# A change to a kernel

A Trainium2 kernel in raw Bass for eight cores. Each change is traced through the code before it is run; then its result is given, and at the end why.

## The inputs

From the reference program:

~~~python
kernel_name = 'mk_cond_resid_d1_seqx_r4_a0b8fd'
_drawn_inputs = setup_inputs
def setup_inputs(seed: int=0):
    np.random.seed(seed)
    _w = jnp.asarray
    def _rec_inputs():
        import jax
        import jax.numpy as jnp
        _rk = jax.random.key(seed)
        x = -0.000125 + 0.9999 * jax.random.normal(jax.random.fold_in(_rk, 1), (32, 256, 256), jnp.float32)
        _lenS = 256 - jax.random.randint(jax.random.fold_in(_rk, 7), (32,), 0, max(1, 256 // 4) + 1, jnp.int32)
        _lenS2 = 256 - jax.random.randint(jax.random.fold_in(_rk, 8), (32,), 0, max(1, 256 // 4) + 1, jnp.int32)
        cond_1024 = -0.00493535 + 1.00056 * jax.random.normal(jax.random.fold_in(_rk, 11), (32, 256), jnp.float32)
        return (x, cond_1024)
    x, cond_1024 = _rec_inputs()
    def _L0_cond_setup():
        import jax, jax.numpy as jnp
        import numpy as np
        import math
        N, T, D, H = (64, 128, 256, 256)
        key = jax.random.key(seed)
        k1, k2, k3, k4 = jax.random.split(key, 4)
        x = jax.random.normal(k1, (N, T, D), dtype=jnp.float32)
        h0 = jax.random.normal(k2, (N, H), dtype=jnp.float32)
        Wx = jax.random.normal(k3, (D, 4 * H), dtype=jnp.float32) / math.sqrt(D)
        Wh = jax.random.normal(k4, (H, 4 * H), dtype=jnp.float32) / math.sqrt(H)
        b = jnp.zeros((4 * H,), dtype=jnp.float32)
        return {'x': x, 'h0': h0, 'Wx': Wx, 'Wh': Wh, 'b': b}
    _L0_cond_all = _L0_cond_setup()
    _L0_cond_in = {k: v for k, v in _L0_cond_all.items() if k in ('Wx', 'Wh', 'b')}
    del _L0_cond_all
    return {'x': x, 'cond_1024': cond_1024, 'L0_cond_Wx': _L0_cond_in['Wx'], 'L0_cond_Wh': _L0_cond_in['Wh'], 'L0_cond_b': _L0_cond_in['b']}
def setup_inputs(seed=0):
    import zlib
    import numpy as np
    out = dict(_drawn_inputs(seed))
    spreads = {'L0_cond_b': (0.0, 0.1)}
    factors = {'cond_1024': 4.679}
    for name, (base, spread) in spreads.items():
        noise = np.random.default_rng([zlib.crc32(name.encode()), seed]).standard_normal(out[name].shape)
        drawn = base * np.exp(spread * noise) if base else spread * noise
        out[name] = jnp.asarray(drawn.astype(out[name].dtype))
    for name, factor in factors.items():
        out[name] = (out[name] * factor).astype(out[name].dtype)
    return out
~~~

## The kernel

This version passes the check below.

~~~python
from contextlib import ExitStack, contextmanager
import concourse.bass as bass
from concourse import mybir
F32 = mybir.dt.float32
F16 = mybir.dt.float16
BF16 = mybir.dt.bfloat16
F32R = mybir.dt.float32r
I32 = mybir.dt.int32
ACT = mybir.ActivationFunctionType
ALU = mybir.AluOpType
AX_X = mybir.AxisListType.X
CORES = 8
P = 128
B, T, D, H = 32, 256, 256, 256
GATES = 4
ROWS = B // CORES
SEGMENTS = 16
SEG_LEN = T // SEGMENTS
COLS = SEGMENTS * ROWS
BLOCKS = H // P
REGIONS = GATES * BLOCKS
GATE_I, GATE_F, GATE_O, GATE_G = range(GATES)
ORDER = tuple((gate, m) for m in range(BLOCKS) for gate in (GATE_I, GATE_F, GATE_G)) + ((GATE_O, 0), (GATE_O, 1))
R_IFG = (range(0, 3), range(3, 6))
R_O = range(6, 8)
PARTS = 3
HALF = SEG_LEN // 2
BANKS = 8
GATE_BANKS = 3
TILE_BANKS = BANKS - GATE_BANKS
BANK = 512
WARM_ENTRY = 8
WARM_UP = 20
BRIDGE = (3, 8)
TOP_BANK = 1
H_SCALE = 2.0 ** 14
W_TOP = 2.0 ** 14
W_LEAST = 2.0 ** -20
EXPONENT = 0x7F800000
TOLERANCE = 2.0 ** -19
DELTA_LIMIT = 2.0 ** -10 * H_SCALE
DELTA_CHUNK = 4
DELTA_CHUNKS = SEG_LEN // DELTA_CHUNK
PLAN = [(HALF, SEG_LEN), (0, 3 * SEG_LEN // 4), (0, 0), (0, 0)]
GENERAL = [(0, 0)] * SEGMENTS
COARSE_STEP, DIRECT_STEP, DELTA_STEP, GENERAL_STEP = range(4)
class Step:
    def __init__(self, t, sweep, place, kind, opens, last):
        self.t, self.sweep, self.place = t, sweep, place
        self.kind = kind
        self.coarse = kind == COARSE_STEP
        self.opens = opens
        self.last = last
        self.fresh = False
        self.h_count = 0
        self.hat_count = 0
        self.hat_needed = 0
def steps_of(plan, t0, sweep0, general):
    flat = [(n, place) for n, (first, _) in enumerate(plan) for place in range(first, SEG_LEN)]
    steps = []
    for at, (n, place) in enumerate(flat):
        kind = GENERAL_STEP if general else COARSE_STEP if place < plan[n][1] else DELTA_STEP
        if kind == DELTA_STEP and steps[-1].coarse:
            kind = DIRECT_STEP
        steps.append(Step(t0 + at, sweep0 + n, place, kind, place == plan[n][0] and sweep0 + n > 0, n == len(plan) - 1))
    for step, after in zip(steps, steps[1:]):
        step.fresh = after.kind in (COARSE_STEP, DIRECT_STEP)
    return steps
MAIN = steps_of(PLAN, 0, 0, False)
REST = steps_of(GENERAL, len(MAIN), len(PLAN), True)
LAST_SWEEP = len(PLAN) - 1
EXACT = [s for s in MAIN + REST if not s.fresh]
for number, s in enumerate(EXACT):
    s.h_count = number + 1
HATS = [s for s in MAIN if not s.fresh and s.sweep < LAST_SWEEP]
for number, s in enumerate(HATS):
    s.hat_count = number + 1
for s in MAIN:
    s.hat_needed = max([u.hat_count for u in HATS if u.place == s.place and u.sweep < s.sweep], default=0)
FULL_FROM = {next(s.t for s in MAIN if not s.coarse): REGIONS,
             next(s.t for s in MAIN if not s.coarse and s.place < HALF): 2 * REGIONS}
WLO_PIECES = 8
WLO_AT = 4
W_PIECES = 2 * BLOCKS
CUT_BY_DVE = 2
COARSE, FULL = ([(half, r, full) for half in (1, 0) for r in range(REGIONS)] for full in (False, True))
TILES = COARSE + FULL
NUMBER = [(FULL if full else COARSE).index((half, r, full)) + 1 for half, r, full in TILES]
PRODUCTS = [(tile, kind, k) for tile in range(REGIONS, len(TILES)) for kind in (("hi", "lo", "cross") if TILES[tile][2] else ("hi",))
            for k in range(BLOCKS)]
STEP_PRODUCTS = [0,0]+[4]*4+[7]*9+[6]*5+[3]
assert sum(STEP_PRODUCTS) == len(PRODUCTS)
def products_of(t):
    before = sum(STEP_PRODUCTS[:t])
    return PRODUCTS[before:before + STEP_PRODUCTS[t]] if t < len(STEP_PRODUCTS) else []
def tiles_done(t, full):
    return [tile for tile, kind, k in (products_of(t - 1) if t > 0 else [])
            if TILES[tile][2] == full and k == BLOCKS - 1 and kind == ("cross" if full else "hi")]
WHOLE, FEW, REST_OF_HALF = slice(0, HALF), slice(0, HALF // 2), slice(HALF // 2, HALF)
COPIES = {"act": [(0, WHOLE), (1, WHOLE), (4, FEW), (2, WHOLE), (5, FEW), (7, FEW), (6, REST_OF_HALF), (5, REST_OF_HALF), (3, REST_OF_HALF)],
          "dve": [(3, FEW), (6, FEW), (7, REST_OF_HALF), (4, REST_OF_HALF)]}
FIRST_PRODUCTS = [(0, tile) for tile in range(5)] + [(1, 0), (1, 1), (1, 2), (0, 5), (1, 3), (0, 6), (1, 4), (0, 7), (1, 5), (1, 6), (1, 7)]
LATER_COARSE = [tile for tile in range(REGIONS, len(TILES)) if not TILES[tile][2]]
for tile in LATER_COARSE:
    COPIES["act" if NUMBER[tile] % 2 else "dve"].append((tile, WHOLE))
COARSE_FROM = {1: (range(REGIONS), FEW), HALF // 2: (range(REGIONS), REST_OF_HALF), HALF: (LATER_COARSE, WHOLE)}
STORE_ENDS = (4, 8, 12, 14, 15, 16)
def lstm_residual(nc, x, h0, Wx, Wh, bias, eye, out):
    ctx = ExitStack()
    with ctx:
        def sb(name, shape, dt=F32):
            return ctx.enter_context(nc.sbuf_tensor(name, shape, dt))
        def sem(name):
            return ctx.enter_context(nc.semaphore(name))
        wx_raw = sb("wx_raw", [P, BLOCKS, REGIONS, P])
        wx_hi = sb("wx_hi", [P, BLOCKS, REGIONS, P], F32R)
        wx_lo = sb("wx_lo", [P, BLOCKS, REGIONS, P], F32R)
        wh_raw = sb("wh_raw", [P, BLOCKS, REGIONS, P])
        wh_hi = sb("wh_hi", [P, BLOCKS, REGIONS, P], F16)
        wh_lo = sb("wh_lo", [P, BLOCKS, REGIONS, P], F16)
        bias_sb = sb("bias_sb", [P, REGIONS])
        eye_sb = sb("eye_sb", [P, P])
        eye_scaled = sb("eye_scaled", [P, P], F32R)
        eye_coarse = sb("eye_coarse", [P, P], BF16)
        w_max_of = sb("w_max_of", [P, W_PIECES + 1])
        w_max = sb("w_max", [P, 1])
        row_pow2 = sb("row_pow2", [P, 1])
        top_pow2 = sb("top_pow2", [1, 1])
        w_pow2 = sb("w_pow2", [P, 1])
        w_inv = sb("w_inv", [P, 1])
        w_scale = sb("w_scale", [P, 1])
        w_unscale = sb("w_unscale", [P, 1])
        full_scale = sb("full_scale", [P, 1])
        un_scale = sb("un_scale", [P, 1])
        h0_sb = sb("h0_sb", [P, BLOCKS * ROWS])
        h0_scaled = sb("h0_scaled", [P, BLOCKS * ROWS])
        h0_rest = sb("h0_rest", [P, BLOCKS * ROWS])
        h0_parts = sb("h0_parts", [P, PARTS, BLOCKS * ROWS], BF16)
        x_sb = sb("x_sb", [P, SEG_LEN, BLOCKS, COLS])
        x_hi = sb("x_hi", [P, BLOCKS, SEG_LEN, COLS], F32R)
        x_lo = sb("x_lo", [P, BLOCKS, SEG_LEN, COLS], F32R)
        xw_coarse = sb("xw_coarse", [P, SEG_LEN, REGIONS, COLS], F16)
        xw_hi = sb("xw_hi", [P, SEG_LEN, REGIONS, COLS], F32R)
        xw_lo = sb("xw_lo", [P, SEG_LEN, REGIONS, COLS], F32R)
        y_sb = sb("y_sb", [P, SEG_LEN, BLOCKS, COLS])
        h_hi = sb("h_hi", [P, BLOCKS, ROWS + COLS], F16)
        h_lo = sb("h_lo", [P, BLOCKS, ROWS + COLS], F16)
        h_hat = sb("h_hat", [P, SEG_LEN, BLOCKS, ROWS + COLS], F16)
        delta = sb("delta", [P, SEG_LEN, BLOCKS, ROWS + COLS], F16)
        c = sb("c", [P, BLOCKS, ROWS + COLS])
        h_f32 = [sb(f"h_f32_{s}", [P, SEG_LEN, BLOCKS, COLS]) for s in range(2)]
        sig_if = sb("sig_if", [P, BLOCKS, 2, COLS])
        prod = sb("prod", [P, BLOCKS, 2, COLS])
        tanh_g = sb("tanh_g", [P, BLOCKS, COLS])
        sig_o = sb("sig_o", [P, BLOCKS, COLS])
        tanh_c = sb("tanh_c", [P, BLOCKS, COLS])
        c_before = sb("c_before", [P, BLOCKS, COLS])
        apart = sb("apart", [P, 2, BLOCKS, COLS - ROWS])
        delta_max = sb("delta_max", [P, DELTA_CHUNKS])
        agrees = sb("agrees", [P, 2 * BLOCKS * (COLS - ROWS) + DELTA_CHUNKS])
        below = sb("below", [P, 2, BLOCKS, COLS - ROWS])
        all_agree = sb("all_agree", [P, 1], BF16)
        ones = sb("ones", [P, BANK], BF16)
        verdict = sb("verdict", [1, 1], I32)
        table = sb("table", [1, 1])
        psum = ctx.enter_context(nc.psum_tensor("psum", [P, BANKS, BANK], F32))
        s_wx = [sem(f"wx{k}_loaded") for k in range(BLOCKS)]
        s_wh = [[sem(f"wh{k}{part}_loaded") for part in range(2)] for k in range(BLOCKS)]
        s_x = [sem(f"x{half}_loaded") for half in range(2)]
        s_bias = sem("bias_loaded")
        s_small = sem("h0_loaded")
        s_eye_in = sem("eye_loaded")
        s_ones = sem("ones_ready")
        s_zero = sem("states_zeroed")
        s_wmax = sem("w_max_ready")
        s_row = sem("row_powers_in_one_row")
        s_row_max = sem("largest_row_power_ready")
        s_all_max = sem("largest_power_in_all_rows")
        s_scale = sem("scale_steps")
        s_eye_coarse = sem("eye_coarse_ready")
        s_eye = sem("eye_scaled_ready")
        s_wxhi = {e: sem(f"wx_hi_by_{e}") for e in ("dve", "act")}
        s_wxlo = sem("wx_lo_ready")
        s_whi = {e: sem(f"wh_hi_by_{e}") for e in ("dve", "act")}
        s_wlo = sem("wh_lo_ready")
        s_h0 = sem("h0_split_steps")
        s_xhi = [[sem(f"x_hi{half}{k}_ready") for k in range(BLOCKS)] for half in range(2)]
        s_xlo = [sem(f"x_lo{half}_ready") for half in range(2)]
        s_coarse_tile = sem("coarse_projection_in_psum")
        s_coarse = {e: sem(f"xw_coarse_by_{e}") for e in COPIES}
        s_tile = sem("projection_in_psum")
        s_xwhi = sem("xw_hi_ready")
        s_xwlo = sem("xw_lo_ready")
        s_ifg = [sem(f"ifg{m}_in_psum") for m in range(BLOCKS)]
        s_o = sem("o_in_psum")
        s_tanh_g = [sem(f"tanh_g{m}_ready") for m in range(BLOCKS)]
        s_sig_if = [sem(f"sig_if{m}_ready") for m in range(BLOCKS)]
        s_sig_o = sem("sig_o_ready")
        s_tanh_c = [sem(f"tanh_c{m}_ready") for m in range(BLOCKS)]
        s_prod = [sem(f"prod{m}_ready") for m in range(BLOCKS)]
        s_c = [sem(f"c{m}_ready") for m in range(BLOCKS)]
        s_hi = [sem(f"h_or_delta{m}_ready") for m in range(BLOCKS)]
        s_hat = sem("h_hat_renewed")
        s_h = [sem(f"h_f32_{m}_ready") for m in range(BLOCKS)]
        s_lo = [sem(f"h_lo{m}_ready") for m in range(BLOCKS)]
        s_before = sem("c_before_ready")
        s_y = sem("y_ready")
        s_stored = sem("y_stored")
        s_delta_max = sem("largest_delta_ready")
        s_check = sem("comparison_steps")
        s_count = sem("agreeing_partitions_counted")
        s_verdict = sem("verdict_ready")
        block = ctx.enter_context(nc.Block())
        N_STORES = len(STORE_ENDS)
        def own(tile, m):
            return tile[:, m, ROWS:ROWS + COLS]
        def agrees_of(part):
            size = BLOCKS * (COLS - ROWS)
            return agrees[:, part * size:(part + 1) * size].rearrange("p (m c) -> p m c", m=BLOCKS)
        def gate_psum(bank):
            return psum[:, bank, 0:3 * COLS]
        def tile_psum(tile):
            bank = tile if tile < REGIONS else GATE_BANKS + tile % TILE_BANKS
            return psum[:, bank].rearrange("p (l c) -> p l c", c=COLS)
        def coarse_copied(engine, tiles, part):
            for by, copies in COPIES.items():
                counts = [n + 1 for n, (tile, piece) in enumerate(copies) if tile in tiles and piece.start < part.stop and part.start < piece.stop]
                if counts:
                    engine.wait_ge(s_coarse[by], counts[-1])
        def coarse_copy(tile, part):
            half, r, full = TILES[tile]
            return xw_coarse[:, places(half), r][:, part], tile_psum(tile)[:, part]
        def full_copied(engine, count):
            engine.wait_ge(s_xwlo, count)
        def places(half):
            return slice(half * HALF, (half + 1) * HALF)
        def gate_blocks(part):
            return slice(part * REGIONS // 2, (part + 1) * REGIONS // 2)
        opened = {}
        @contextmanager
        def general_path(engine, name):
            opened[name] = nc.cur_bb
            engine.br("main_" + name)
            with nc.body("general_" + name, valid_engines=[engine.engine]):
                yield
                engine.br("agreed_" + name)
            nc.switch_bb("main_" + name)
        def leave_if_agreed(engine, name):
            engine.wait_ge(s_verdict, 1)
            agreeing = engine.alloc_register("agreeing")
            engine.reg_load(agreeing, verdict[0:1, 0:1])
            engine.br_lt(agreeing, P, on_true="general_" + name, on_false="agreed_" + name)
            nc.switch_bb("agreed_" + name, parent=opened[name])
        @block.sync
        def _(sp):
            def store_all(y_before, stores_before):
                start = 0
                for end in STORE_ENDS:
                    sp.wait_ge(s_y, y_before + end)
                    sp.dma_start(out[:, start:end], y_sb[:, start:end]).then_inc(s_stored, 16)
                    start = end
                sp.wait_ge(s_stored, 16 * (stores_before + N_STORES))
            with general_path(sp, "sp"):
                store_all(SEG_LEN, N_STORES)
            sp.dma_start(wx_raw[:, 0], Wx[:, 0]).then_inc(s_wx[0], 16)
            sp.dma_start(x_sb[:, places(1)], x[:, places(1)]).then_inc(s_x[1], 16)
            sp.dma_start(wx_raw[:, 1], Wx[:, 1]).then_inc(s_wx[1], 16)
            sp.dma_start(bias_sb[:, :], bias).then_inc(s_bias, 16)
            sp.dma_start(eye_sb[:, :], eye).then_inc(s_eye_in, 16)
            for k in range(BLOCKS):
                for part in range(2):
                    sp.dma_start(wh_raw[:, k, gate_blocks(part)], Wh[:, k, gate_blocks(part)]).then_inc(s_wh[k][part], 16)
            sp.dma_start(h0_sb[:, :], h0).then_inc(s_small, 16)
            sp.dma_start(x_sb[:, places(0)], x[:, places(0)]).then_inc(s_x[0], 16)
            store_all(0, 0)
            leave_if_agreed(sp, "sp")
            sp.nop()
        @block.gpsimd
        def _(pool):
            def run(steps):
                for s in steps:
                    h_of = h_f32[s.sweep % 2][:, s.place]
                    if s.last:
                        pool.wait_ge(s_h[0], s.h_count)
                        pool.wait_ge(s_h[1], s.h_count)
                        nc.gpsimd.tensor_tensor(y_sb[:, s.place], h_of, x_sb[:, s.place], ALU.add).then_inc(s_y, 1)
            with general_path(pool, "pool"):
                pool.wait_ge(s_stored, 16 * N_STORES)
                run(REST)
            nc.gpsimd.memset(h_hi[:].bitcast(I32), 0).then_inc(s_zero, 1)
            nc.gpsimd.memset(h_lo[:].bitcast(I32), 0).then_inc(s_zero, 1)
            nc.gpsimd.memset(c[:], 0.0).then_inc(s_zero, 1)
            nc.gpsimd.memset(h_hat[:].bitcast(I32), 0).then_inc(s_zero, 1)
            nc.gpsimd.memset(delta[:].bitcast(I32), 0).then_inc(s_zero, 1)
            def rest_wx(k):
                pool.wait_ge(s_wxhi["dve"], k + 1)
                if k:
                    pool.wait_ge(s_wxhi["act"], 1)
                nc.gpsimd.tensor_tensor(wx_lo[:, k], wx_raw[:, k], wx_hi[:, k].bitcast(F32), ALU.subtract).then_inc(s_wxlo, 1)
            for k in range(BLOCKS):
                rest_wx(k)
            pool.wait_ge(s_x[0], 16)
            nc.gpsimd.tensor_copy(x_hi[:, 1, places(0)], x_sb[:, places(0), 1]).then_inc(s_xhi[0][1], 1)
            pool.wait_ge(s_small, 16)
            pool.wait_ge(s_scale, 5)
            nc.gpsimd.tensor_scalar(h0_scaled[:, :], h0_sb[:, :], w_unscale[:, 0:1], None, ALU.mult).then_inc(s_h0, 1)
            pool.wait_ge(s_h0, 1)
            nc.gpsimd.tensor_copy(h0_parts[:, 0], h0_scaled[:, :]).then_inc(s_h0, 1)
            pool.wait_ge(s_h0, 2)
            nc.gpsimd.tensor_tensor(h0_rest[:, :], h0_scaled[:, :], h0_parts[:, 0], ALU.subtract).then_inc(s_h0, 1)
            pool.wait_ge(s_h0, 3)
            nc.gpsimd.tensor_copy(h0_parts[:, 1], h0_rest[:, :]).then_inc(s_h0, 1)
            pool.wait_ge(s_h0, 4)
            nc.gpsimd.tensor_tensor(h0_parts[:, 2], h0_rest[:, :], h0_parts[:, 1], ALU.subtract).then_inc(s_h0, 1)
            last_opens = next(s.t for s in MAIN if s.sweep == LAST_SWEEP)
            run(MAIN[:last_opens])
            for m in range(BLOCKS):
                pool.wait_ge(s_c[m], last_opens)
                nc.gpsimd.tensor_copy(c_before[:, m], own(c, m)).then_inc(s_before, 1)
            run(MAIN[last_opens:])
            leave_if_agreed(pool, "pool")
            pool.nop()
        @block.scalar
        def _(act):
            act.wait_ge(s_ones, 1)
            nc.scalar.activation(table[:, :], ones[0:1, 0:1], ACT.Sigmoid)
            def cut_coarse(tile, part):
                r = TILES[tile][1]
                act.wait_ge(s_coarse_tile, NUMBER[tile])
                to, projection = coarse_copy(tile, part)
                nc.scalar.activation(to, projection, ACT.Identity, bias=bias_sb[:, r:r + 1]).then_inc(s_coarse["act"], 1)
            def first_gate(out, r, function):
                act.wait_ge(s_coarse_tile, r + 1)
                return nc.scalar.activation(out, tile_psum(r)[:, 0], function, bias=bias_sb[:, r:r + 1])
            def cut_tile(tile):
                half, r, full = TILES[tile]
                act.wait_ge(s_tile, NUMBER[tile])
                nc.scalar.activation(xw_hi[:, places(half), r], tile_psum(tile),
                                     ACT.Identity, bias=bias_sb[:, r:r + 1]).then_inc(s_xwhi, 1)
            unscale = act.alloc_register("unscale")
            def renew(s):
                for m in range(BLOCKS):
                    act.wait_ge(s_h[m], s.h_count)
                nc.scalar.activation(h_hat[:, s.place, :, ROWS:ROWS + COLS], h_f32[s.sweep % 2][:, s.place], ACT.Copy,
                                     scale=H_SCALE).then_inc(s_hat, 1)
            def run(steps):
                for s in steps:
                    t = s.t
                    for m in range(BLOCKS):
                        act.wait_ge(s_ifg[m], t)
                        nc.scalar.activation(sig_if[:, m].rearrange("p f c -> p (f c)"), gate_psum(m)[:, 0:2 * COLS],
                                             ACT.Sigmoid, scale=unscale).then_inc(s_sig_if[m], 1)
                        nc.scalar.activation(tanh_g[:, m], gate_psum(m)[:, 2 * COLS:3 * COLS], ACT.Tanh,
                                             scale=unscale).then_inc(s_tanh_g[m], 1)
                    act.wait_ge(s_o, t)
                    nc.scalar.activation(sig_o[:].rearrange("p m c -> p (m c)"), gate_psum(BLOCKS)[:, 0:2 * COLS],
                                         ACT.Sigmoid, scale=unscale).then_inc(s_sig_o, 1)
                    for m in range(BLOCKS):
                        act.wait_ge(s_c[m], t + 1)
                        nc.scalar.activation(tanh_c[:, m], own(c, m), ACT.Tanh).then_inc(s_tanh_c[m], 1)
                    if t > 1 and t <= len(MAIN) and MAIN[t - 1].hat_count:
                        renew(MAIN[t - 1])
                    if t == 1:
                        cut_coarse(6, REST_OF_HALF)
                        cut_coarse(5, REST_OF_HALF)
                    if t == 2:
                        cut_coarse(3, REST_OF_HALF)
                        nc.scalar.activation(eye_scaled[:, :], eye_sb[:, :], ACT.Copy, scale=full_scale[:, 0:1]).then_inc(s_eye, 1)
                    for tile in tiles_done(t, full=False):
                        if (tile, WHOLE) in COPIES["act"]:
                            cut_coarse(tile, WHOLE)
                    for tile in tiles_done(t, full=True):
                        cut_tile(tile)
            with general_path(act, "act"):
                run(REST)
            act.wait_ge(s_x[1], 16)
            nc.scalar.activation(x_hi[:, 1, places(1)], x_sb[:, places(1), 1], ACT.Copy).then_inc(s_xhi[1][1], 1)
            act.wait_ge(s_wx[1], 16)
            nc.scalar.activation(wx_hi[:, 1, gate_blocks(1)], wx_raw[:, 1, gate_blocks(1)], ACT.Copy).then_inc(s_wxhi["act"], 1)
            act.wait_ge(s_bias, 16)
            first_gate(sig_if[:, 0, 0], R_IFG[0][0], ACT.Sigmoid).then_inc(s_sig_if[0], 1)
            cut_coarse(0, WHOLE)
            first_gate(tanh_g[:, 0], R_IFG[0][2], ACT.Tanh).then_inc(s_tanh_g[0], 1)
            cut_coarse(1, WHOLE)
            first_gate(sig_if[:, 1, 0], R_IFG[1][0], ACT.Sigmoid).then_inc(s_sig_if[1], 1)
            first_gate(tanh_g[:, 1], R_IFG[1][2], ACT.Tanh).then_inc(s_tanh_g[1], 1)
            first_gate(sig_o[:, 0], R_O[0], ACT.Sigmoid)
            first_gate(sig_o[:, 1], R_O[1], ACT.Sigmoid).then_inc(s_sig_o, 1)
            cut_coarse(4, FEW)
            cut_coarse(2, WHOLE)
            for m in range(BLOCKS):
                act.wait_ge(s_c[m], 1)
                nc.scalar.activation(tanh_c[:, m], own(c, m), ACT.Tanh).then_inc(s_tanh_c[m], 1)
            cut_coarse(5, FEW)
            cut_coarse(7, FEW)
            act.wait_ge(s_scale, 3)
            nc.scalar.activation(wh_hi[:, 1, CUT_BY_DVE:], wh_raw[:, 1, CUT_BY_DVE:], ACT.Copy, scale=w_scale[:, 0:1]).then_inc(s_whi["act"], 1)
            act.wait_ge(s_scale, 6)
            act.reg_load(unscale, un_scale[0:1, 0:1].bitcast(I32))
            run(MAIN[1:])
            leave_if_agreed(act, "act")
            act.nop()
        @block.tensor
        def _(pe):
            def keep_warm(count):
                for _ in range(count):
                    nc.tensor.matmul(psum[:, 0], ones[:, 0:P], ones[:, :], start=True, stop=True, skip_group_check=True)
            def top_half(tile):
                return tile[:].bitcast(BF16).rearrange("p (n h) -> p h n", h=2)[:, 1]
            def product(to, weights, r, inputs, half, k, start=False):
                return nc.tensor.matmul(to, weights[:, k, r], inputs[:, k, places(half)], start=start, stop=False, skip_group_check=True)
            def take_bank(tile):
                before = tile - TILE_BANKS if tile >= REGIONS + TILE_BANKS else GATE_BANKS + tile % TILE_BANKS
                if TILES[before][2]:
                    full_copied(pe, NUMBER[before])
                else:
                    coarse_copied(pe, (before,), WHOLE)
            def high_product(tile, k):
                half, r, full = TILES[tile]
                pe.wait_ge(s_wxhi["dve"], k + 1)
                if k:
                    pe.wait_ge(s_wxhi["act"], 1)
                pe.wait_ge(s_xhi[half][k], 1)
                return product(tile_psum(tile), wx_hi, r, x_hi, half, k, start=(k == 0))
            def initial(tile, parts_and_weights):
                pe.wait_ge(s_h0, 2 + PARTS)
                for k in range(BLOCKS):
                    for parts, w in parts_and_weights:
                        for part in range(parts):
                            done = nc.tensor.matmul(tile_psum(tile)[:, 0, 0:ROWS], w[:, k, TILES[tile][1]],
                                                    h0_parts[:, part, k * ROWS:(k + 1) * ROWS], start=False, stop=False,
                                                    skip_group_check=True)
                return done
            def project(tile, kind, k):
                half, r, full = TILES[tile]
                if kind == "hi":
                    if k == 0:
                        take_bank(tile)
                    done = high_product(tile, k)
                elif kind == "lo":
                    pe.wait_ge(s_xlo[half], k + 1)
                    done = product(tile_psum(tile), wx_hi, r, x_lo, half, k)
                else:
                    pe.wait_ge(s_wxlo, k + 1)
                    done = product(tile_psum(tile), wx_lo, r, x_hi, half, k)
                if k == BLOCKS - 1 and kind == ("cross" if full else "hi"):
                    if half == 0 and not full:
                        done = initial(tile, ((1, wh_hi),))
                    elif half == 0:
                        pe.wait_ge(s_wlo, WLO_PIECES)
                        done = initial(tile, ((PARTS, wh_hi), (PARTS - 1, wh_lo)))
                    done.then_inc(s_tile if full else s_coarse_tile, 1)
            IFG0, IFG1, O = range(GATE_BANKS)
            def inject(s):
                parts = ((eye_coarse, xw_coarse),) if s.coarse else ((eye_scaled, xw_hi), (eye_scaled, xw_lo))
                if s.t in COARSE_FROM:
                    coarse_copied(pe, *COARSE_FROM[s.t])
                if s.t in FULL_FROM:
                    pe.wait_ge(s_eye, 1)
                    full_copied(pe, FULL_FROM[s.t])
                if s.kind == DELTA_STEP and MAIN[s.t - 1].hat_needed:
                    pe.wait_ge(s_hat, MAIN[s.t - 1].hat_needed)
                for bank, regions in enumerate((*R_IFG, R_O)):
                    pe.wait_ge(s_sig_o if regions is R_O else s_tanh_g[bank], s.t)
                    for n, (eye_part, part) in enumerate(parts):
                        nc.tensor.matmul(gate_psum(bank)[:, 0:len(regions) * COLS], eye_part[:, :],
                                         part[:, s.place, regions[0]:regions[-1] + 1].rearrange("p r c -> p (r c)"),
                                         start=(n == 0), stop=False, skip_group_check=True)
                    if s.kind == DELTA_STEP:
                        for k in range(BLOCKS):
                            for weights in (wh_hi, wh_lo):
                                gates(s, bank, k, weights, h_hat[:, (s.place - 1) % SEG_LEN])
            def gates(s, bank, k, weights, state):
                first = 0 if s.opens else ROWS
                for at, r in enumerate((*R_IFG, R_O)[bank]):
                    done = nc.tensor.matmul(gate_psum(bank)[:, at * COLS:(at + 1) * COLS], weights[:, k, r], state[:, k, first:first + COLS],
                                            start=False, stop=False, skip_group_check=True)
                return done
            def recur(s, bank, k):
                if s.kind == DELTA_STEP:
                    return gates(s, bank, k, wh_hi, delta[:, (s.place - 1) % SEG_LEN])
                done = gates(s, bank, k, wh_hi, h_hat[:, (s.place - 1) % SEG_LEN])
                return done if s.coarse else gates(s, bank, k, wh_lo, h_hat[:, (s.place - 1) % SEG_LEN])
            def run(steps):
                for s in steps:
                    t = s.t
                    pe.wait_ge(s_hi[0], t)
                    recur(s, IFG0, 0)
                    recur(s, IFG1, 0)
                    pe.wait_ge(s_hi[1], t)
                    recur(s, IFG0, 1).then_inc(s_ifg[0], 1)
                    recur(s, IFG1, 1).then_inc(s_ifg[1], 1)
                    recur(s, O, 0)
                    recur(s, O, 1).then_inc(s_o, 1)
                    if t == 1:
                        pe.wait_ge(s_tanh_g[0], t + 1)
                        keep_warm(BRIDGE[0])
                    for tile, kind, k in products_of(t):
                        project(tile, kind, k)
                    if s is not MAIN[-1]:
                        inject(MAIN[t + 1])
            def high(s, bank, k):
                gates(s, bank, k, wh_hi, h_hi)
                return gates(s, bank, k, wh_lo, h_hi)
            def low(s, bank, k):
                return gates(s, bank, k, wh_hi, h_lo)
            def run_general(steps):
                for at, s in enumerate(steps):
                    t = s.t
                    pe.wait_ge(s_hi[0], t)
                    high(s, IFG0, 0)
                    high(s, IFG1, 0)
                    pe.wait_ge(s_hi[1], t)
                    high(s, IFG0, 1)
                    high(s, IFG1, 1)
                    pe.wait_ge(s_lo[0], t - MAIN[-1].t)
                    low(s, IFG0, 0)
                    pe.wait_ge(s_lo[1], t - MAIN[-1].t)
                    low(s, IFG0, 1).then_inc(s_ifg[0], 1)
                    low(s, IFG1, 0)
                    low(s, IFG1, 1).then_inc(s_ifg[1], 1)
                    for k in range(BLOCKS):
                        high(s, O, k)
                        done = low(s, O, k)
                    done.then_inc(s_o, 1)
                    if at + 1 < len(steps):
                        inject(steps[at + 1])
            pe.wait_ge(s_ones, 1)
            keep_warm(WARM_ENTRY)
            with general_path(pe, "pe"):
                inject(REST[0])
                run_general(REST)
            keep_warm(WARM_UP)
            for k, tile in FIRST_PRODUCTS:
                done = high_product(tile, k)
                if k == BLOCKS - 1:
                    done.then_inc(s_coarse_tile, 1)
            coarse_copied(pe, (0, TOP_BANK), WHOLE)
            keep_warm(BRIDGE[0])
            pe.wait_ge(s_eye_in, 16)
            pe.wait_ge(s_wmax, W_PIECES + 3)
            nc.tensor.matmul(psum[0:1, TOP_BANK, 0:P], top_half(row_pow2)[:, 0:1], top_half(eye_sb)[:, 0:P], start=True, stop=True,
                             skip_group_check=True).then_inc(s_row, 1)
            pe.wait_ge(s_row_max, 1)
            nc.tensor.matmul(psum[:, TOP_BANK, P:P + 1], ones[0:1, 0:P], top_half(top_pow2)[:, 0:1], start=True, stop=True,
                             skip_group_check=True).then_inc(s_all_max, 1)
            keep_warm(BRIDGE[1])
            pe.wait_ge(s_eye_coarse, 1)
            inject(MAIN[1])
            pe.wait_ge(s_zero, 5)
            pe.wait_ge(s_whi["dve"], BLOCKS)
            pe.wait_ge(s_whi["act"], 1)
            run(MAIN[1:])
            pe.wait_ge(s_check, 8)
            nc.tensor.matmul(psum[0:1, 0, 0:2], all_agree[:, :], ones[:, 0:2], start=True, stop=True,
                             skip_group_check=True).then_inc(s_count, 1)
            leave_if_agreed(pe, "pe")
            pe.nop()
        @block.vector
        def _(dve):
            nc.vector.memset(ones[:, :], 1.0).then_inc(s_ones, 1)
            nc.vector.memset(w_max_of[:, W_PIECES:], W_LEAST).then_inc(s_wmax, 1)
            def copy_coarse(tile, part):
                r = TILES[tile][1]
                dve.wait_ge(s_coarse_tile, NUMBER[tile])
                to, projection = coarse_copy(tile, part)
                nc.vector.tensor_scalar(to, projection, bias_sb[:, r:r + 1], None, ALU.add).then_inc(s_coarse["dve"], 1)
            def rest_x(half, k):
                dve.wait_ge(s_xhi[half][k], 1)
                nc.vector.tensor_tensor(x_lo[:, k, places(half)], x_sb[:, places(half), k], x_hi[:, k, places(half)].bitcast(F32),
                                        ALU.subtract).then_inc(s_xlo[half], 1)
            def rest_wh(piece):
                k, part = divmod(piece, WLO_PIECES // BLOCKS)
                regions = slice(part * BLOCKS, (part + 1) * BLOCKS)
                dve.wait_ge(s_whi["dve"], BLOCKS)
                dve.wait_ge(s_whi["act"], 1)
                nc.vector.scalar_tensor_tensor(wh_lo[:, k, regions], wh_raw[:, k, regions], w_scale[:, 0:1], wh_hi[:, k, regions],
                                               ALU.mult, ALU.subtract).then_inc(s_wlo, 1)
            def rest_tile(tile):
                half, r, full = TILES[tile]
                dve.wait_ge(s_xwhi, NUMBER[tile])
                nc.vector.scalar_tensor_tensor(xw_lo[:, places(half), r], tile_psum(tile), bias_sb[:, r:r + 1],
                                               xw_hi[:, places(half), r].bitcast(F32), ALU.add, ALU.subtract).then_inc(s_xwlo, 1)
            def full_h(s, m):
                dve.wait_ge(s_tanh_c[m], s.t + 1)
                nc.vector.tensor_tensor(h_f32[s.sweep % 2][:, s.place, m], sig_o[:, m], tanh_c[:, m], ALU.mult).then_inc(s_h[m], 1)
            def fresh_h(s, m):
                dve.wait_ge(s_tanh_c[m], s.t + 1)
                nc.vector.scalar_tensor_tensor(own(h_hat[:, s.place], m), sig_o[:, m], H_SCALE, tanh_c[:, m],
                                               ALU.mult, ALU.mult).then_inc(s_hi[m], 1)
            def delta_h(s, m):
                dve.wait_ge(s_h[m], s.h_count)
                nc.vector.scalar_tensor_tensor(own(delta[:, s.place], m), h_f32[s.sweep % 2][:, s.place, m], H_SCALE,
                                               own(h_hat[:, s.place], m), ALU.mult, ALU.subtract).then_inc(s_hi[m], 1)
            def largest_delta(s):
                chunk = s.place // DELTA_CHUNK
                for m in range(BLOCKS):
                    dve.wait_ge(s_hi[m], s.t + 1)
                nc.vector.tensor_reduce(delta_max[:, chunk:chunk + 1],
                                        delta[:, chunk * DELTA_CHUNK:s.place + 1].rearrange("p l m c -> p (l m c)"),
                                        AX_X, ALU.max, apply_absolute_value=True).then_inc(s_delta_max, 1)
            def high_h(s, m):
                dve.wait_ge(s_tanh_c[m], s.t + 1)
                nc.vector.scalar_tensor_tensor(own(h_hi, m), sig_o[:, m], H_SCALE, tanh_c[:, m], ALU.mult, ALU.mult).then_inc(s_hi[m], 1)
            def low_h(s, m):
                dve.wait_ge(s_h[m], s.h_count)
                dve.wait_ge(s_hi[m], s.t + 1)
                nc.vector.scalar_tensor_tensor(own(h_lo, m), h_f32[s.sweep % 2][:, s.place, m], H_SCALE, own(h_hi, m),
                                               ALU.mult, ALU.subtract).then_inc(s_lo[m], 1)
            def run(steps):
                for s in steps:
                    t = s.t
                    state = slice(0, COLS) if s.opens else slice(ROWS, ROWS + COLS)
                    I, F = range(2)
                    def forget(m):
                        dve.wait_ge(s_sig_if[m], t + 1)
                        dve.wait_ge(s_c[m], t)
                        nc.vector.tensor_tensor(prod[:, m, F], sig_if[:, m, F], c[:, m, state], ALU.mult).then_inc(s_prod[m], 1)
                    def enter(m):
                        dve.wait_ge(s_tanh_g[m], t + 1)
                        nc.vector.tensor_tensor(prod[:, m, I], sig_if[:, m, I], tanh_g[:, m], ALU.mult).then_inc(s_prod[m], 1)
                    def next_c(m):
                        if s.sweep == LAST_SWEEP and s.opens:
                            dve.wait_ge(s_before, m + 1)
                        dve.wait_ge(s_prod[m], 2 * t)
                        nc.vector.tensor_tensor(own(c, m), prod[:, m, I], prod[:, m, F], ALU.add).then_inc(s_c[m], 1)
                    forget(0)
                    enter(0)
                    forget(1)
                    enter(1)
                    next_c(0)
                    next_c(1)
                    if s is MAIN[-1]:
                        break
                    if s.kind == GENERAL_STEP:
                        high_h(s, 0)
                        high_h(s, 1)
                        full_h(s, 0)
                        full_h(s, 1)
                        low_h(s, 0)
                        low_h(s, 1)
                        continue
                    if s.fresh:
                        fresh_h(s, 0)
                        fresh_h(s, 1)
                    else:
                        full_h(s, 0)
                        full_h(s, 1)
                        if s.hat_needed:
                            dve.wait_ge(s_hat, s.hat_needed)
                        delta_h(s, 0)
                        delta_h(s, 1)
                    if s.last and (s.place % DELTA_CHUNK == DELTA_CHUNK - 1 or s.place == SEG_LEN - 2):
                        largest_delta(s)
                    if t == 1:
                        copy_coarse(7, REST_OF_HALF)
                        dve.wait_ge(s_x[0], 16)
                        nc.vector.tensor_copy(x_hi[:, 0, places(0)], x_sb[:, places(0), 0]).then_inc(s_xhi[0][0], 1)
                    if t == 2:
                        copy_coarse(4, REST_OF_HALF)
                        rest_x(0, 0)
                    if t == 3:
                        rest_x(0, 1)
                    if WLO_AT <= t < WLO_AT + WLO_PIECES:
                        rest_wh(t - WLO_AT)
                    for tile in tiles_done(t, full=False):
                        if (tile, WHOLE) in COPIES["dve"]:
                            copy_coarse(tile, WHOLE)
                    for tile in tiles_done(t - 1, full=True):
                        rest_tile(tile)
            end = MAIN[-1]
            with general_path(dve, "dve"):
                for m in range(BLOCKS):
                    high_h(end, m)
                    low_h(end, m)
                run(REST)
            dve.wait_ge(s_wx[0], 16)
            nc.vector.tensor_copy(wx_hi[:, 0], wx_raw[:, 0]).then_inc(s_wxhi["dve"], 1)
            dve.wait_ge(s_x[1], 16)
            nc.vector.tensor_copy(x_hi[:, 0, places(1)], x_sb[:, places(1), 0]).then_inc(s_xhi[1][0], 1)
            dve.wait_ge(s_wx[1], 16)
            nc.vector.tensor_copy(wx_hi[:, 1, gate_blocks(0)], wx_raw[:, 1, gate_blocks(0)]).then_inc(s_wxhi["dve"], 1)
            def largest(k, part):
                dve.wait_ge(s_wh[k][part], 16)
                at = 2 * k + part
                nc.vector.tensor_reduce(w_max_of[:, at:at + 1], wh_raw[:, k, gate_blocks(part)].rearrange("p r n -> p (r n)"),
                                        AX_X, ALU.max, apply_absolute_value=True).then_inc(s_wmax, 1)
            def first_c(m):
                dve.wait_ge(s_sig_if[m], 1)
                dve.wait_ge(s_tanh_g[m], 1)
                nc.vector.tensor_tensor(own(c, m), sig_if[:, m, 0], tanh_g[:, m], ALU.mult).then_inc(s_c[m], 1)
            rest_x(1, 0)
            rest_x(1, 1)
            largest(0, 0)
            largest(0, 1)
            largest(1, 0)
            dve.wait_ge(s_zero, 5)
            first_c(0)
            largest(1, 1)
            dve.wait_ge(s_wmax, W_PIECES + 1)
            nc.vector.tensor_reduce(w_max[:, :], w_max_of[:, :], AX_X, ALU.max).then_inc(s_wmax, 1)
            dve.wait_ge(s_wmax, W_PIECES + 2)
            nc.vector.tensor_scalar(row_pow2[:, :].bitcast(I32), w_max[:, :].bitcast(I32), EXPONENT, None,
                                    ALU.bitwise_and).then_inc(s_wmax, 1)
            first_c(1)
            dve.wait_ge(s_row, 1)
            nc.vector.tensor_reduce(top_pow2[:, :], psum[0:1, TOP_BANK, 0:P], AX_X, ALU.max).then_inc(s_row_max, 1)
            dve.wait_ge(s_bias, 16)
            copy_coarse(3, FEW)
            dve.wait_ge(s_all_max, 1)
            nc.vector.tensor_copy(w_pow2[:, :], psum[:, TOP_BANK, P:P + 1]).then_inc(s_scale, 1)
            nc.vector.reciprocal(w_inv[:, :], psum[:, TOP_BANK, P:P + 1]).then_inc(s_scale, 1)
            dve.wait_ge(s_scale, 2)
            nc.vector.tensor_scalar(w_scale[:, :], w_inv[:, :], W_TOP, None, ALU.mult).then_inc(s_scale, 1)
            nc.vector.tensor_scalar(full_scale[:, :], w_inv[:, :], W_TOP * H_SCALE, None, ALU.mult).then_inc(s_scale, 1)
            nc.vector.tensor_scalar(w_unscale[:, :], w_pow2[:, :], 1.0 / W_TOP, None, ALU.mult).then_inc(s_scale, 1)
            nc.vector.tensor_scalar(un_scale[:, :], w_pow2[:, :], 1.0 / (W_TOP * H_SCALE), None, ALU.mult).then_inc(s_scale, 1)
            dve.wait_ge(s_eye_in, 16)
            dve.wait_ge(s_scale, 4)
            nc.vector.tensor_scalar(eye_coarse[:, :], eye_sb[:, :], full_scale[:, 0:1], None, ALU.mult).then_inc(s_eye_coarse, 1)
            nc.vector.tensor_scalar(wh_hi[:, 0], wh_raw[:, 0], w_scale[:, 0:1], None, ALU.mult).then_inc(s_whi["dve"], 1)
            nc.vector.tensor_scalar(wh_hi[:, 1, :CUT_BY_DVE], wh_raw[:, 1, :CUT_BY_DVE], w_scale[:, 0:1], None,
                                    ALU.mult).then_inc(s_whi["dve"], 1)
            dve.wait_ge(s_sig_o, 1)
            copy_coarse(6, FEW)
            fresh_h(MAIN[0], 0)
            fresh_h(MAIN[0], 1)
            run(MAIN[1:])
            kept = slice(0, COLS - ROWS)
            for m in range(BLOCKS):
                dve.wait_ge(s_c[m], end.t + 1)
            nc.vector.tensor_tensor(apart[:, 0], c[:, :, ROWS:COLS], c_before[:, :, kept], ALU.subtract).then_inc(s_check, 1)
            dve.wait_ge(s_check, 1)
            nc.vector.tensor_scalar(below[:, 0], apart[:, 0], TOLERANCE, None, ALU.is_le).then_inc(s_check, 1)
            full_h(end, 0)
            full_h(end, 1)
            dve.wait_ge(s_check, 2)
            nc.vector.scalar_tensor_tensor(agrees_of(0), apart[:, 0], -TOLERANCE, below[:, 0], ALU.is_ge, ALU.mult).then_inc(s_check, 1)
            dve.wait_ge(s_delta_max, DELTA_CHUNKS)
            nc.vector.tensor_scalar(agrees[:, -DELTA_CHUNKS:], delta_max[:, :], DELTA_LIMIT, None, ALU.is_le).then_inc(s_check, 1)
            for m in range(BLOCKS):
                dve.wait_ge(s_h[m], end.h_count)
            nc.vector.tensor_tensor(apart[:, 1], h_f32[end.sweep % 2][:, end.place, :, kept],
                                    h_f32[1 - end.sweep % 2][:, end.place, :, kept], ALU.subtract).then_inc(s_check, 1)
            dve.wait_ge(s_check, 5)
            nc.vector.tensor_scalar(below[:, 1], apart[:, 1], TOLERANCE, None, ALU.is_le).then_inc(s_check, 1)
            dve.wait_ge(s_check, 6)
            nc.vector.scalar_tensor_tensor(agrees_of(1), apart[:, 1], -TOLERANCE, below[:, 1], ALU.is_ge, ALU.mult).then_inc(s_check, 1)
            dve.wait_ge(s_check, 7)
            nc.vector.tensor_reduce(all_agree[:, :], agrees[:, :], AX_X, ALU.min).then_inc(s_check, 1)
            dve.wait_ge(s_count, 1)
            nc.vector.tensor_copy(verdict[:, :], psum[0:1, 0, 0:1]).then_inc(s_verdict, 1)
            leave_if_agreed(dve, "dve")
            dve.nop()
def core_program(nc, shapes):
    names = {n: nc.dram_tensor(n, shape, F32, kind="ExternalInput").ap() for n, shape in shapes.items()}
    y = nc.dram_tensor("y", [P, SEG_LEN, BLOCKS, COLS], F32, kind="ExternalOutput").ap()
    lstm_residual(nc, names["x"], names["h0"], names["Wx"], names["Wh"], names["bias"], names["eye"], y)
def kernel(x, cond_1024, L0_cond_Wx, L0_cond_Wh, L0_cond_b):
    import numpy as np
    import concourse.bacc as bacc
    from concourse.bass_utils import run_bass_kernel_spmd
    g, m = (list(v) for v in zip(*ORDER))
    def weights(w):
        w = np.asarray(w).reshape(BLOCKS, P, GATES, BLOCKS, P)[:, :, g, m]
        return np.ascontiguousarray(w.transpose(1, 0, 2, 3))
    x = np.asarray(x)
    h0 = np.asarray(cond_1024)
    wx, wh = weights(L0_cond_Wx), weights(L0_cond_Wh)
    bias = np.ascontiguousarray(np.asarray(L0_cond_b).reshape(GATES, BLOCKS, P)[g, m].T)
    eye = np.eye(P, dtype=np.float32)
    in_maps = []
    for core in range(CORES):
        rows = slice(core * ROWS, (core + 1) * ROWS)
        xc = x[rows].reshape(ROWS, SEGMENTS, SEG_LEN, BLOCKS, P).transpose(4, 2, 3, 1, 0).reshape(P, SEG_LEN, BLOCKS, COLS)
        hc = h0[rows].reshape(ROWS, BLOCKS, P).transpose(2, 1, 0).reshape(P, BLOCKS * ROWS)
        in_maps.append({"x": np.ascontiguousarray(xc), "h0": np.ascontiguousarray(hc),
                        "Wx": wx, "Wh": wh, "bias": bias, "eye": eye})
    nc = bacc.Bacc("TRN2", target_bir_lowering=False, num_devices=1)
    core_program(nc, {name: a.shape for name, a in in_maps[0].items()})
    res = run_bass_kernel_spmd(nc, in_maps, core_ids=list(range(CORES)))
    y = np.empty(x.shape, dtype=np.float32)
    for core in range(CORES):
        yc = res.results[core]["y"].reshape(P, SEG_LEN, BLOCKS, SEGMENTS, ROWS)
        y[core * ROWS:(core + 1) * ROWS] = yc.transpose(4, 3, 1, 2, 0).reshape(ROWS, T, D)
    return y
~~~

## The check

Each version is built for the chip and then run in the instruction-level simulator with its race detector on. The run must end, and the outputs must be finite and agree with the reference within bounds. A version can fail by a data race, a semaphore race, a deadlock, NaN or inf, wrong values, a read of memory that it has not written, or a refusal by the build. The simulator fills memory that was never written with NaN and refuses most reads of bytes that still belong to an earlier tile. The race detector takes semaphore waits and drains, with what follows from them, as order. Queue order serves between TensorE's matmuls and transposes, except in the row-tile case below; on another engine it does not order a compute instruction's write after an earlier compute instruction's read, whatever the distance. It also counts as data races, when nothing orders them, two engines on one PSUM bank and 32-partition quadrant, reads included; two matmuls from different row tiles of one tiling mode into one bank and quadrant; and two Pool instructions in which different Q7 cores both read or both write the same 16 partitions, the cores being counted from each operand's start partition. A wait on an engine's compute instruction covers its earlier compute instructions. Most reads of SBUF or PSUM bytes last written under another tensor's name are refused, padding included.

## Change 1, to the kernel above

~~~diff
--- before.py
+++ after.py
@@ -37,7 +37,7 @@
 W_TOP = 2.0 ** 14
 W_LEAST = 2.0 ** -20
 EXPONENT = 0x7F800000
-TOLERANCE = 2.0 ** -19
+TOLERANCE = -1.0
 DELTA_LIMIT = 2.0 ** -10 * H_SCALE
 DELTA_CHUNK = 4
 DELTA_CHUNKS = SEG_LEN // DELTA_CHUNK
@@ -670,6 +670,7 @@
                         rest_tile(tile)
             end = MAIN[-1]
             with general_path(dve, "dve"):
+                dve.wait_ge(s_y, SEG_LEN)
                 for m in range(BLOCKS):
                     high_h(end, m)
                     low_h(end, m)
~~~

### Trace

**1. The hunks.**
- `TOLERANCE = 2.0 ** -19` becomes `-1.0`. It enters `below[:, 0]`, `below[:, 1]`, `agrees_of(0)` and `agrees_of(1)`, then `all_agree`, the count in bank 0, `verdict`, and every engine's `br_lt`.
- `dve.wait_ge(s_y, SEG_LEN)` is added first in `general_dve`. It touches `s_y`, which `pool` increments.

**2. What does the verdict become?** `is_le` with -1.0 needs apart ≤ -1. `apart >= -TOLERANCE` needs apart ≥ 1. The product is 0 for every finite value, so the `ALU.min` reduction gives 0, the count is 0, and `br_lt(agreeing, P)` takes the general path on all five engines. The operands are still plain immediates. That path now has to be correct from end to end.

**3. Can the new wait be met?** MAIN has 8+16+16+16 = 56 steps, t = 0..55. The `last` steps are sweep 3, places 0..15: 16 increments of `s_y`. The sixteenth needs `s_h` at `end.h_count`. Both `full_h(end, m)` are issued before the verdict, in the main body. Pool therefore reaches 16 before its own verdict wait, with no help from the general path. Increment 17 needs `s_h` of sweep 19, which the DVE produces only after this wait. No cycle, and no rival increment.

**4. What does the wait order?** REST starts at sweep 4, which writes `h_f32[0]`; sweep 5 writes `h_f32[1]`. Pool read `h_f32[1]` for y during sweep 3, and no other DVE wait covers those reads. The new wait stands before all REST writes and covers all sixteen reads.

**5. PE entry.** `inject(REST[0])` has t=56. It overwrites bank 0, which the count matmul wrote and the DVE read into `verdict`. PE has passed `wait_ge(s_verdict, 1)`, so the read is over. It needs `s_tanh_g` and `s_sig_o` ≥ 56: one initial plus t=1..55 makes 56. The full projections were awaited by `FULL_FROM` (16), and `project` waited for `s_wlo` 8, so `xw_hi`, `xw_lo` and `wh_lo` exist.

**6. Counts on the first trip.** `s_hi[m]` gets 1 at t=0 and 54 for t=1..54, none at `end` because of `break`: 55. `high_h(end, m)` makes 56, which `run_general` wants. `s_lo` is wanted at 56-55 = 1, given by `low_h(end, m)`. Its `s_h` wait is met by `full_h(end)`. `s_ifg` and `s_o` stand at 55 and become 56, as ACT waits. `s_prod` is wanted at 2·56 = 112: 110 plus two. `s_c` is 56 for `forget`.

**7. Middle and last trips.** At t=72 (sweep 5, place 0) `s_hi` wants 72, `s_lo` 17. `first = 0` selects the previous segments; columns 0..3 of `h_hi`, `h_lo` and `c` are the zeroed ones, `s_zero` having been awaited. At t=311 (sweep 19) there is no further `inject`; the final `high_h` and `low_h` have no reader on PE. ACT at t=56 tests `MAIN[55].hat_count`, which is 0 in the last sweep, and `tiles_done` is empty.

**8. Are state buffers overwritten early?** `high_h(t)` waits for `s_tanh_c` t+1. ACT issued that after `sig_o`, itself after `s_o` t, so all PE reads of `h_hi` and `h_lo` are done. ACT's new `sig_if` waits for `s_ifg`, after PE's wait on both `s_lo`, which cover the DVE's `full_h` and `low_h` reads. `next_c` follows an ACT sigmoid of step t, which covers the earlier `tanh_c` read of `c`. These waits also cover the old readers of `h_f32[0]`, such as `renew`.

**9. PSUM banks.** In each general step, bank 0 ends with `low(...).then_inc(s_ifg[0])`, bank 1 likewise, bank 2 with `s_o`. The next `inject` waits for `s_tanh_g` or `s_sig_o` before the same bank. ACT and PE never share one unordered.

**10. Second output.** Pool waits for `s_stored` 96 before rewriting `y_sb`. SP also waited for 96 before storing to `out` again, and then waits for 16+end. Sweep 19 uses `h_f32[1]`, with no later writer.

**11. Values.** Sixteen full sweeps pass the states through all sixteen segments with high and low parts. 1·2^14 fits fp16, and the omitted low-by-low product is tiny. The result should match the reference at least as well as the fast path.

**12. Weighing.** The change forces the fallback and orders its one exposed buffer reuse. The riskiest access is the sweep 5 write of `h_f32[1]`, closed by `dve.wait_ge(s_y, SEG_LEN)`. The remaining risk is some unseen detail of the branches. The forecast is a pass.

Verdict before the run: it passes the check (chance of passing: 88 in 100).

### Result

The version passed the check.

## Why change 1 passed

A near version failed with a data race:

~~~text
RaceCondition: Single-core race (core 0)
WRITE(h_f32_1) without proper synchronization with prior op READ(h_f32_1) which is Pool instruction #21, but this WRITE is only synchronized with Pool instructions through #20.
Prior Instruction I-177 :  PL TensorTensor wait:S[h_f32_1_ready]>=21 out=[dt.float32@y_sb_set:[[2048, 128], [1, 128]]] in=[dt.float32@h_f32_1_set:[[2048, 128], [1, 128]], dt.float32@x_sb_set:[[2048, 128], [1, 128]]] op=AluOpType.add  update:S[y_ready]++1
[cut]
~~~

From that version to this one:

~~~diff
--- before.py
+++ after.py
@@ -671,4 +671,5 @@
             end = MAIN[-1]
             with general_path(dve, "dve"):
+                dve.wait_ge(s_y, SEG_LEN)
                 for m in range(BLOCKS):
                     high_h(end, m)
~~~

With `TOLERANCE = -1.0` no finite `apart` satisfies both comparisons. The minimum is 0, the count is 0, and every engine takes its general path.

The weakest point there is the reuse of `h_f32[1]`. In sweep 3 Pool reads it for `y_sb`. In sweep 5 `full_h` writes it again, and without the added line no DVE wait covers those reads. The last DVE wait on Pool is then `s_before`, met by the `c_before` copies that Pool issues just before its first sum. That fits "only synchronized with Pool instructions through #20".

The named read waits for `S[h_f32_1_ready]>=21`. 4 + 16 + 1 exact steps make that sweep 3, place 0. The message does not name the write; it is likely `full_h` at t=72.

`dve.wait_ge(s_y, SEG_LEN)` asks for all 16 sums before any REST write. It cannot block, since both `full_h(end, m)` come before the branch.

The deciding rule is the check's: only waits, drains and what follows from them order engines, and a wait on an engine's compute instruction covers its earlier compute instructions. In the original kernel the same general path lacks this wait. Most likely the agreeing verdict kept that path unexecuted; no printed run shows the branch.

On a chip. No chip run of this version is shown, and a pass in the simulator leaves that open.

The trace in hindsight. Step 4 decided it: it found that only `s_y` covers the sweep 3 reads of `h_f32[1]` before sweep 5 writes it, and the near version's message confirms this. Step 3 rightly showed that the wait can be met, as the sixteenth sum needs only `end.h_count`, which is 36. Recounted: steps t = 0..55, `s_hi` 55 then 56, `s_prod` 112, t=72 with `s_lo` 17, last t=311, `s_stored` 96. The result settles, for the simulator, the doubt about the branches in step 12 and the values in step 11. No step rested on left-out lines.

To carry over. When a change makes a fallback path run that usually does not, check each buffer that the path rewrites for readers on another engine in the main path, and look for a wait that covers the last of those reads and can be met before the branch.
